# Layernormed input gated by a decaying scan, then quantized two-layer ReLU FFN

A Trainium2 kernel in raw Bass, and a series of changes to it. Each change is traced through the code, then its result is given.

The kernel runs three phases over the batches, each engine following its own in-order program and meeting the others only through counting semaphores. Phase A loads `x` and `ctx_in` into four slots, squares the context on ACT, scans it with `decay_mat` matmuls in `ps` banks 0 to 3, and stores `x2` to DRAM with statistics gathered on DVE and GpSimd, while both weights are turned to integers, transposed in banks 4 to 7 and copied to `w1T` and `w2T`. Phase B reloads `x2`, rounds and transposes it into `xq`, and finds the maxima of the hidden sums. Phase C applies the hidden scales, accumulates the second product in banks 4 to 7 and adds the bias and `x2`. The shapes and the arena assertion give `NF` = 16, `NB` = 32 and `NG` = 8, and `work` and the arena inside `xq` are reused between phases.

## The inputs

The reference program's inputs, by name, type and shape:

~~~text
x: float32 [32, 512, 512]
ctx_1024: float32 [32, 512, 512]
L0_ffn_w1: float32 [2048, 512]
L0_ffn_b1: float32 [2048]
L0_ffn_w2: float32 [512, 2048]
L0_ffn_b2: float32 [512]
~~~

## The kernel

This version passes the check below.

~~~python
from contextlib import ExitStack
import concourse.bass as bass
from concourse import mybir
ALU = mybir.AluOpType
ACT = mybir.ActivationFunctionType
AX = mybir.AxisListType
F32 = mybir.dt.float32
BF16 = mybir.dt.bfloat16
P = 128
BANK = 512
DECAY = 0.9
LN_EPS = 1e-5
Q_EPS = 1e-8
ROUND_POS = 2.0 ** 23
ROUND_ANY = 1.5 * 2.0 ** 23
XS = 4
HQ = 8
HV = 2
HB = 4
KEPT = 4
AHEAD = 2
def wait_count(eng, sem, count):
    if isinstance(count, int) and count <= 0:
        return
    eng.wait_ge(sem, count)
def build(nc, x, ctx_in, w1, b1, w2, b2, out):
    NB, S, D = x.shape
    F = w1.shape[0]
    NI = S // P
    KD = D // P
    NF = F // P
    NU = NB * NI
    ROW = NI * D
    NP2 = NF // 2
    NC = NF - 2 * KEPT
    def spread_over(n, k):
        return [(q + 1) * k // n > q * k // n for q in range(n)]
    kept_b = spread_over(NP2, KEPT)
    order_b = [(NC // 2 + sum(kept_b[:q])) if kept_b[q] else q - sum(kept_b[:q]) for q in range(NP2)]
    kept_c = spread_over(NF, 2 * KEPT)
    order_c = [(NC + sum(kept_c[:q])) if kept_c[q] else q - sum(kept_c[:q]) for q in range(NF)]
    place_c = {f: q for q, f in enumerate(order_c)}
    assert D == BANK and S == BANK and NI == KD == 4 and NF % HQ == 0 and NB % XS == 0
    x_rows = x.rearrange("b (i p) d -> b p i d", p=P)
    ctx_rows = ctx_in.rearrange("b (i p) d -> b p i d", p=P)
    out_rows = out.rearrange("b (i p) d -> b p i d", p=P)
    w1_rows = w1.rearrange("(c p) d -> p c d", p=P)
    w2_rows = w2.rearrange("(k p) f -> p k f", p=P)
    b1_rows = b1.rearrange("(c p) -> c p", p=P)
    b2_rows = b2.rearrange("(k p) -> k p", p=P)
    h_dram = nc.dram_tensor("hidden_scratch", [NB, KEPT, P, 2 * S], F32, kind="Internal").ap()
    x2_dram = nc.dram_tensor("x2_scratch", [NB, P, ROW], F32, kind="Internal").ap()
    with ExitStack() as es:
        def sb(name, shape, dt=F32):
            return es.enter_context(nc.sbuf_tensor(name, shape, dt))
        def sem(name):
            return es.enter_context(nc.semaphore(name))
        xq = sb("xq", [P, NB * KD * S], BF16)
        arena = xq[:, :].bitcast(F32)
        o = NF * D + NF * D // 2
        rs = [arena[:, o + n * ROW:o + (n + 1) * ROW].rearrange("p (i d) -> p i d", i=NI) for n in range(2)]
        o += 2 * ROW
        ct = [arena[:, o + n * ROW:o + (n + 1) * ROW].rearrange("p (i d) -> p i d", i=NI) for n in range(XS)]
        o += XS * ROW
        xt = [arena[:, o + n * ROW:o + (n + 1) * ROW].rearrange("p (i d) -> p i d", i=NI) for n in range(XS)]
        assert o + XS * ROW == NB * KD * S // 2
        w1T = sb("w1T", [P, KD, F], BF16)
        w2T = sb("w2T", [P, NF, D], BF16)
        ident = sb("ident", [P, P])
        ident_b = sb("ident_b", [P, P], BF16)
        ones = sb("ones", [P, P])
        diag = sb("diag", [P, P])
        st1 = sb("st1", [P, XS, NI, 6])
        st2 = sb("st2", [P, XS, NI, 6])
        rowmax = sb("rowmax", [P, XS, NI])
        pw1 = sb("pw1", [P, 8, NI])
        pw2 = sb("pw2", [P, 10, XS * NI])
        half = sb("half", [P, XS * NI])
        neg_half = sb("neg_half", [P, XS * NI])
        per_row = sb("per_row", [P, XS * NI])
        eps = sb("eps", [P, XS * NI])
        mean1 = sb("mean1", [P, XS, NI])
        rstd1 = sb("rstd1", [P, XS, NI])
        mean2 = sb("mean2", [P, NU])
        rstd2 = sb("rstd2", [P, NU])
        zrow = sb("zrow", [P, NU])
        qa = zrow
        qb = sb("qb", [P, NU])
        round_any = sb("round_any", [P, 1])
        wmax = [sb("wmax1", [P, NF]), sb("wmax2", [P, KD])]
        sw = [sb("sw1", [P, NF]), sb("sw2", [P, KD])]
        isw = [sb("isw1", [P, NF]), sb("isw2", [P, KD])]
        brow = sb("brow", [NF, P])
        brow2 = sb("brow2", [KD, P])
        b1c = sb("b1c", [P, NF])
        b2c = sb("b2c", [P, KD])
        rb = pw2
        s1 = sb("s1", [P, 1])
        is1 = sb("is1", [P, 1])
        s2 = sb("s2", [P, 1])
        is2 = sb("is2", [P, 1])
        cmax = sb("cmax", [P, 6])
        cs1 = sb("cs1", [P, NF])
        bq1 = sb("bq1", [P, NF])
        hm = sb("hm", [P, 3, NF])
        hs = sb("hs", [P, NF])
        hb = sb("hb", [P, NF])
        cs2 = sb("cs2", [P, KD])
        bq2 = sb("bq2", [P, KD])
        cs2_bc = sb("cs2_bc", [P, D])
        bq2_bc = sb("bq2_bc", [P, D])
        work = sb("work", [P, 4 * ROW + 2 * D])
        x2t = [work[:, n * ROW:(n + 1) * ROW].rearrange("p (i d) -> p i d", i=NI) for n in range(2)]
        qi = [work[:, (4 + n) * ROW // 2:(5 + n) * ROW // 2].bitcast(BF16).rearrange("p (i d) -> p i d", i=NI) for n in range(2)]
        hkeep = [work[:, 3 * ROW + n * 2 * S:3 * ROW + (n + 1) * 2 * S].rearrange("p (n t) -> p n t", n=2) for n in range(2)]
        hmax = work[:, 4 * ROW:4 * ROW + NB * NF]
        x2c = work[:, 0:ROW].rearrange("p (i d) -> p i d", i=NI)
        hload = [work[:, ROW + n * 2 * S:ROW + (n + 1) * 2 * S].rearrange("p (n t) -> p n t", n=2) for n in range(2)]
        ot = work[:, 2 * ROW:3 * ROW].rearrange("p (i d) -> p i d", i=NI)
        hq = work[:, 3 * ROW:3 * ROW + HQ * S // 2].bitcast(BF16).rearrange("p (n t) -> p n t", n=HQ)
        hv = work[:, 4 * ROW:4 * ROW + HV * S].rearrange("p (n t) -> p n t", n=HV)
        decay_mat = work[:, 4 * ROW:4 * ROW + S]
        diag_cs, diag_bq = ot[:, 0, :], ot[:, 1, :]
        w_stage = [arena[:, 0:NF * D], work[:, 0:4 * ROW]]
        w_int_rows = arena[:, NF * D:NF * D + NF * D // 2].bitcast(BF16)
        decays, impulse = xt[XS - 1][:, 0, :], xt[XS - 1][:, 1, :]
        ps = es.enter_context(nc.psum_tensor("ps", [P, 8, BANK], F32))
        consts_ready = sem("consts_ready")
        gp_step = sem("gp_step")
        ln1_step = sem("ln1_step")
        ln2_step = sem("ln2_step")
        dve_step = sem("dve_step")
        x_loaded = [sem(f"x_loaded{n}") for n in range(XS)]
        ctx_loaded = [sem(f"ctx_loaded{n}") for n in range(XS)]
        ctx_squared = sem("ctx_squared")
        scan_ready = sem("scan_ready")
        scan_scaled = sem("scan_scaled")
        stats1_in = sem("stats1_in")
        stats1_ready = sem("stats1_ready")
        prod_done = sem("prod_done")
        x2_done = sem("x2_done")
        stats2_in = sem("stats2_in")
        stats2_ready = sem("stats2_ready")
        x2_stored = [sem(f"x2_stored{n}") for n in range(XS)]
        w_loaded = [sem(f"w_loaded{n}") for n in range(2)]
        b_loaded = sem("b_loaded")
        w_scale = sem("w_scale")
        w_int = sem("w_int")
        w_turned = sem("w_turned")
        w_kept = sem("w_kept")
        b_turned = sem("b_turned")
        b_kept = sem("b_kept")
        diag_ready = sem("diag_ready")
        spread_ready = sem("spread_ready")
        q_scales = sem("q_scales")
        x2_loaded = [sem(f"x2_loaded{n}") for n in range(2)]
        x_scaled = sem("x_scaled")
        x_int = sem("x_int")
        x_turned = sem("x_turned")
        xq_kept = sem("xq_kept")
        hid_ready = sem("hid_ready")
        hid_maxed = sem("hid_maxed")
        h_scales = sem("h_scales")
        h_ready = sem("h_ready")
        h_scaled = sem("h_scaled")
        h_int = sem("h_int")
        acc_ready = sem("acc_ready")
        acc_read = sem("acc_read")
        out_scales = sem("out_scales")
        hq_used = sem("hq_used")
        h_copied = sem("h_copied")
        h_stored = [sem(f"h_stored{n}") for n in range(2)]
        h_loaded = [sem(f"h_loaded{n}") for n in range(2)]
        x2c_loaded = sem("x2c_loaded")
        bias_added = sem("bias_added")
        out_ready = sem("out_ready")
        out_stored = sem("out_stored")
        NG = NB // XS
        STRAIGHT = AHEAD * XS
        block = es.enter_context(nc.Block())
        def batches(eng, step):
            for j in range(STRAIGHT):
                step(j, j % XS, j // XS)
            with eng.Fori(AHEAD, NG) as g:
                for n in range(XS):
                    step(g * XS + n, n, g)
        def pairs(eng, step, straight=1):
            for t in range(2 * straight):
                step(t, t % 2, t // 2)
            with eng.Fori(straight, NB // 2) as g:
                for n in range(2):
                    step(g * 2 + n, n, g)
        def singles(eng, step, straight=1):
            for b in range(straight):
                step(b)
            with eng.Fori(straight, NB) as b:
                step(b)
        def is_first(j, n=1):
            return isinstance(j, int) and j < n
        def weight_pieces(j):
            at = {2: (0, 0), 3: (0, 2), 5: (1, 0), 6: (1, 2)}.get(j) if isinstance(j, int) else None
            return [(at[0], at[1]), (at[0], at[1] + 1)] if at else []
        def tp_banks(n):
            return ps[:, 4 + 2 * n:6 + 2 * n, :].rearrange("p n e -> p (n e)").bitcast(BF16)
        @block.sync
        def _(sp):
            def store_x2(j, n):
                sp.wait_ge(x2_done, (j + 1) * NI)
                sp.dma_start(x2_dram[bass.ds(j, 1)].rearrange("b p m -> (b p) m"),
                             xt[n].rearrange("p i d -> p (i d)")).then_inc(x2_stored[n], 16)
            def phase_a(j, n, g):
                if isinstance(j, int) and j == XS - 1:
                    sp.wait_ge(dve_step, 1)
                if not is_first(j, XS):
                    sp.wait_ge(x2_stored[n], g * 16)
                sp.dma_start(xt[n], x_rows[bass.ds(j, 1)].rearrange("b p i d -> (b p) i d")).then_inc(x_loaded[n], 16)
                wait_count(sp, scan_ready, (j - XS + 1) * NI)
                sp.dma_start(ct[n], ctx_rows[bass.ds(j, 1)].rearrange("b p i d -> (b p) i d")).then_inc(ctx_loaded[n], 16)
                if isinstance(j, int) and j == 1:
                    sp.dma_start(w_stage[0].rearrange("p (c d) -> p c d", c=NF), w1_rows).then_inc(w_loaded[0], 16)
                if isinstance(j, int) and j == 2:
                    sp.dma_start(brow[:, :], b1_rows).then_inc(b_loaded, 16)
                    sp.dma_start(brow2[:, :], b2_rows).then_inc(b_loaded, 16)
                if isinstance(j, int) and j == 4:
                    sp.dma_start(w_stage[1].rearrange("p (k f) -> p k f", k=KD), w2_rows).then_inc(w_loaded[1], 16)
                if not is_first(j, 2):
                    store_x2(j - 2, (n - 2) % XS)
            batches(sp, phase_a)
            store_x2(NB - 2, XS - 2)
            store_x2(NB - 1, XS - 1)
            for n in range(XS):
                sp.wait_ge(x2_stored[n], 16 * NG)
            def store_kept(b, k):
                sp.wait_ge(h_copied, b * KEPT + k + 1)
                sp.dma_start(h_dram[bass.ds(b, 1), k].rearrange("b p m -> (b p) m"),
                             hkeep[k % 2].rearrange("p n t -> p (n t)")).then_inc(h_stored[k % 2], 16)
            def phase_b(t, n, g):
                if is_first(t):
                    sp.wait_ge(w_turned, 16)
                wait_count(sp, x_int, t - 1)
                sp.dma_start(x2t[n].rearrange("p i d -> p (i d)"),
                             x2_dram[bass.ds(t, 1)].rearrange("b p m -> (b p) m")).then_inc(x2_loaded[n], 16)
                if not is_first(t, 3):
                    for k in range(KEPT):
                        store_kept(t - 3, k)
            pairs(sp, phase_b, straight=2)
            for b in range(NB - 3, NB):
                for k in range(KEPT):
                    store_kept(b, k)
            for n in range(2):
                sp.wait_ge(h_stored[n], 16 * NB * KEPT // 2)
            def load_kept(b, k):
                if k >= 2:
                    sp.wait_ge(h_scaled, b * NF + place_c[NC + 2 * (k - 2) + 1] + 1)
                else:
                    wait_count(sp, h_scaled, (b - 1) * NF + place_c[NC + 2 * (k - 2 + KEPT) + 1] + 1)
                sp.dma_start(hload[k % 2].rearrange("p n t -> p (n t)"),
                             h_dram[bass.ds(b, 1), k].rearrange("b p m -> (b p) m")).then_inc(h_loaded[k % 2], 16)
            def store_out(b):
                sp.wait_ge(out_ready, (b + 1) * NI)
                sp.dma_start(out_rows[bass.ds(b, 1)].rearrange("b p i d -> (b p) i d"), x2c).then_inc(out_stored, 16)
            def phase_c(b):
                for k in range(KEPT - 1):
                    load_kept(b, k)
                if not is_first(b):
                    store_out(b - 1)
                load_kept(b, KEPT - 1)
                wait_count(sp, out_stored, b * 16)
                sp.dma_start(x2c.rearrange("p i d -> p (i d)"),
                             x2_dram[bass.ds(b, 1)].rearrange("b p m -> (b p) m")).then_inc(x2c_loaded, 16)
            singles(sp, phase_c)
            store_out(NB - 1)
            sp.wait_ge(out_stored, 16 * NB)
        @block.gpsimd
        def _(gp):
            gp.memset(round_any[:, :], ROUND_ANY)
            gp.memset(half[:, :], 0.5)
            gp.memset(per_row[:, :], 1.0 / D)
            gp.memset(eps[:, :], LN_EPS)
            gp.memset(ones[:, :], 1.0)
            gp.memset(decays, DECAY)
            gp.memset(neg_half[:, :], -0.5)
            gp.memset(impulse, 0.0)
            gp.memset(ident[:, :], 0.0)
            gp.memset(ident_b[:, :], 0.0).then_inc(gp_step, 1)
            gp.wait_ge(gp_step, 1)
            for m, w in ((impulse, S), (ident[:, :], P), (ident_b[:, :], P)):
                last = gp.affine_select(out=m, in_=m, compare_op=ALU.not_equal, fill=1.0, base=0,
                                        pattern=[[-1, w]], channel_multiplier=1)
            last.then_inc(consts_ready, 1)
            def row_stats(pw, st, mean, done, base):
                n = st.shape[1]
                me, mo, ve, vo = (st[:, :, k] for k in (1, 4, 2, 5))
                t = [pw[:, k, :] for k in range(8)]
                gp.tensor_tensor(t[0], me, mo, ALU.add)
                gp.tensor_tensor(t[1], ve, vo, ALU.add)
                gp.tensor_tensor(t[2], me, mo, ALU.subtract).then_inc(done, 1)
                gp.wait_ge(done, base + 1)
                gp.tensor_tensor(mean, t[0], half[:, 0:n], ALU.mult)
                gp.tensor_tensor(t[3], t[1], per_row[:, 0:n], ALU.mult)
                gp.tensor_tensor(t[4], t[2], half[:, 0:n], ALU.mult).then_inc(done, 1)
                gp.wait_ge(done, base + 2)
                gp.tensor_tensor(t[5], t[3], eps[:, 0:n], ALU.add)
                gp.tensor_tensor(t[6], t[4], t[4], ALU.mult).then_inc(done, 1)
                gp.wait_ge(done, base + 3)
                gp.tensor_tensor(t[7], t[5], t[6], ALU.add).then_inc(done, 1)
                return t[7]
            def second_stats(g):
                cols = bass.ds(g * (XS * NI), XS * NI)
                wait_count(gp, stats2_ready, g)
                gp.wait_ge(stats2_in, (g + 1) * XS)
                mean = pw2[:, 8, :]
                var = row_stats(pw2, st2[:, :, :, :].rearrange("p n i k -> p (n i) k"), mean, ln2_step, g * 4)
                gp.wait_ge(ln2_step, g * 4 + 4)
                gp.tensor_tensor(pw2[:, 9, :], var, var, ALU.add)
                gp.tensor_tensor(rstd2[:, cols], var, neg_half[:, :], ALU.pow)
                gp.tensor_tensor(mean2[:, cols], pw2[:, 0, :], half[:, :], ALU.mult)
                gp.tensor_tensor(zrow[:, cols], rowmax[:, :, :].rearrange("p n i -> p (n i)"), mean, ALU.subtract).then_inc(stats2_ready, 1)
            def int_weights(w, k):
                if k == 0:
                    gp.wait_ge(w_scale, w + 1)
                rows = (NF, KD)[w] // 4
                quarter = w_stage[w][:, k * 4 * D:(k + 1) * 4 * D]
                for c in range(rows):
                    row = quarter.rearrange("p (c d) -> p c d", c=rows)[:, c, :]
                    last = gp.tensor_scalar(row, row, isw[w][:, k * rows + c:k * rows + c + 1], ROUND_ANY, ALU.mult, ALU.add)
                last.then_inc(gp_step, 1)
                gp.wait_ge(gp_step, 2 + 4 * w + k)
                if w == 1:
                    gp.wait_ge(w_turned, 2 * k + 2)
                gp.tensor_scalar(w_int_rows[:, k * 4 * D:(k + 1) * 4 * D], quarter, 1.0, -ROUND_ANY, ALU.mult, ALU.add).then_inc(w_int, 1)
            def phase_a(j, n, g):
                wait_count(gp, stats1_ready, j)
                gp.wait_ge(stats1_in, j + 1)
                var = row_stats(pw1, st1[:, n], mean1[:, n, :], ln1_step, j * 4)
                gp.wait_ge(ln1_step, j * 4 + 4)
                gp.tensor_tensor(rstd1[:, n, :], var, neg_half[:, 0:NI], ALU.pow).then_inc(stats1_ready, 1)
                if n == 0 and not is_first(j, XS):
                    second_stats(g - 1)
                for w, k in weight_pieces(j):
                    int_weights(w, k)
            batches(gp, phase_a)
            second_stats(NG - 1)
        @block.scalar
        def _(act):
            def scale_scan(j, n):
                act.wait_ge(stats1_ready, j + 1)
                for i in range(NI):
                    act.wait_ge(scan_ready, j * NI + i + 1)
                    wait_count(act, x2_done, (j - 2) * NI + i + 1)
                    act.activation(rs[n % 2][:, i, :], ps[:, i, :], ACT.Copy, scale=rstd1[:, n, i:i + 1]).then_inc(scan_scaled, 1)
            def keep_weights(w, k):
                if (w, k) == (0, 0):
                    act.wait_ge(b_turned, 1)
                    act.activation(b1c[:, :], ps[:, 7, 0:NF], ACT.Copy)
                    act.activation(b2c[:, :], ps[:, 7, NF:NF + KD], ACT.Copy).then_inc(b_kept, 1)
                for h in range(2):
                    act.wait_ge(w_turned, 8 * w + 2 * k + h + 1)
                    bank = ps[:, 4 + (2 * k + h) % 4, :].bitcast(BF16)
                    if w == 0:
                        act.activation(w1T[:, 2 * h:2 * h + 2, k * 4 * P:(k + 1) * 4 * P], bank.rearrange("p (a f) -> p a f", a=2),
                                       ACT.Copy).then_inc(w_kept, 1)
                    else:
                        act.activation(w2T[:, 8 * h:8 * h + 8, k * P:(k + 1) * P], bank.rearrange("p (a f) -> p a f", a=8),
                                       ACT.Copy).then_inc(w_kept, 1)
            def phase_a(j, n, g):
                act.wait_ge(ctx_loaded[n], (g + 1) * 16)
                act.activation(ct[n], ct[n], ACT.Square).then_inc(ctx_squared, 1)
                if not is_first(j):
                    scale_scan(j - 1, (n - 1) % XS)
                if isinstance(j, int):
                    for w, k in weight_pieces(j - 1):
                        keep_weights(w, k)
            batches(act, phase_a)
            scale_scan(NB - 1, XS - 1)
            def keep_sums(b, places):
                for q in places:
                    if kept_b[q]:
                        k = order_b[q] - NC // 2
                        act.wait_ge(hid_ready, b * NP2 + q + 1)
                        if k >= 2:
                            qf = order_b.index(NC // 2 + k - 2)
                            act.wait_ge(hid_maxed, b * NP2 + qf + 1)
                            act.wait_ge(h_stored[k % 2], b * (8 * KEPT) + 16 * (k // 2))
                        elif not is_first(b):
                            qf = order_b.index(NC // 2 + k - 2 + KEPT)
                            act.wait_ge(hid_maxed, (b - 1) * NP2 + qf + 1)
                            act.wait_ge(h_stored[k % 2], b * (8 * KEPT))
                        act.activation(hkeep[k % 2], ps[:, 2 * (q % 2):2 * (q % 2) + 2, :], ACT.Copy).then_inc(h_copied, 1)
            def phase_b(t, n, g):
                for i in range(NI):
                    if not is_first(t, 2):
                        keep_sums(t - 2, range(i * NP2 // NI, (i + 1) * NP2 // NI))
                    if i == 0:
                        act.wait_ge(x2_loaded[n], (g + 1) * 16)
                    if i == 0 and is_first(t):
                        act.wait_ge(q_scales, 1)
                    u = t * NI + i
                    last = act.activation(x2t[n][:, i, :], x2t[n][:, i, :], ACT.Relu, bias=qb[:, bass.ds(u, 1)], scale=qa[:, bass.ds(u, 1)])
                last.then_inc(x_scaled, 1)
            pairs(act, phase_b, straight=2)
            keep_sums(NB - 2, range(NP2))
            keep_sums(NB - 1, range(NP2))
            act.wait_ge(h_scales, 1)
            def phase_c(b):
                for q, f in enumerate(order_c):
                    wait_count(act, h_int, b * NF + q - HV + 1)
                    if kept_c[q]:
                        k, half_of = divmod(f - NC, 2)
                        act.wait_ge(h_loaded[k % 2], b * (8 * KEPT) + 16 * (k // 2 + 1))
                        src = hload[k % 2][:, half_of, :]
                    else:
                        act.wait_ge(h_ready, b * NC + f + 1)
                        src = ps[:, f % HB, :]
                    act.activation(hv[:, q % HV, :], src, ACT.Relu, bias=hb[:, f:f + 1], scale=hs[:, f:f + 1]).then_inc(h_scaled, 1)
            singles(act, phase_c)
        @block.vector
        def _(dve):
            chained = [0]
            def link(ins):
                chained[0] += 1
                ins.then_inc(dve_step, 1)
                dve.wait_ge(dve_step, chained[0])
            dve.wait_ge(consts_ready, 1)
            link(dve.tensor_tensor_scan(decay_mat, decays, impulse, 0.0, ALU.mult, ALU.add))
            def weights(w):
                rows = (NF, KD)[w]
                dve.wait_ge(w_loaded[w], 16)
                link(dve.tensor_reduce(wmax[w][:, :], w_stage[w].rearrange("p (c d) -> p c d", c=rows), AX.X, ALU.max,
                                       apply_absolute_value=True))
                link(dve.tensor_scalar(sw[w][:, :], wmax[w][:, :], Q_EPS, 1.0 / 127.0, ALU.max, ALU.mult))
                dve.reciprocal(isw[w][:, :], sw[w][:, :]).then_inc(w_scale, 1)
            def make_x2(j, n, g):
                dve.wait_ge(stats1_ready, j + 1)
                def product(i):
                    dve.wait_ge(scan_scaled, j * NI + i + 1)
                    dve.scalar_tensor_tensor(rs[n % 2][:, i, :], xt[n][:, i, :], mean1[:, n, i:i + 1], rs[n % 2][:, i, :],
                                             ALU.subtract, ALU.mult).then_inc(prod_done, 1)
                def stats(i):
                    dve.wait_ge(x2_done, j * NI + i + 1)
                    return dve.bn_stats(st2[:, n, i, :], xt[n][:, i, :])
                def add(i):
                    dve.tensor_tensor_reduce(xt[n][:, i, :], rs[n % 2][:, i, :], xt[n][:, i, :], 1.0, -3.0e38, ALU.add, ALU.max,
                                             rowmax[:, n, i:i + 1]).then_inc(x2_done, 1)
                product(0)
                if n == 0:
                    wait_count(dve, stats2_ready, g)
                product(1)
                dve.wait_ge(prod_done, j * NI + 1)
                product(2)
                add(0)
                dve.wait_ge(prod_done, j * NI + 2)
                product(3)
                add(1)
                dve.wait_ge(prod_done, j * NI + 3)
                stats(0)
                add(2)
                dve.wait_ge(prod_done, j * NI + 4)
                stats(1)
                add(3)
                stats(2)
                stats(3).then_inc(stats2_in, 1)
            def phase_a(j, n, g):
                dve.wait_ge(x_loaded[n], (g + 1) * 16)
                for i in range(NI):
                    last = dve.bn_stats(st1[:, n, i, :], xt[n][:, i, :])
                last.then_inc(stats1_in, 1)
                if not is_first(j):
                    make_x2(j - 1, (n - 1) % XS, g - 1 if n == 0 else g)
                if isinstance(j, int) and j in (1, 4):
                    weights(j // 4)
            batches(dve, phase_a)
            make_x2(NB - 1, XS - 1, NG - 1)
            def over_partitions(col, spread):
                dve.tensor_scalar(diag[:, :], ident[:, :], col, None, ALU.mult).then_inc(diag_ready, 1)
                dve.wait_ge(spread_ready, spread)
                link(dve.tensor_reduce(cmax[:, 1:2], ps[:, 4, 0:P], AX.X, ALU.max))
            def round_bias(b, cs, bq):
                w = b.shape[1]
                t = [rb[:, k, 0:w] for k in range(10)]
                link(dve.reciprocal(t[0], cs))
                link(dve.tensor_tensor(t[1], b, t[0], ALU.mult))
                link(dve.tensor_scalar(t[2], t[1], -ROUND_POS, ROUND_POS, ALU.max, ALU.min))
                link(dve.tensor_scalar(t[3], t[2], 0.0, ROUND_POS, ALU.max, ALU.add))
                link(dve.tensor_scalar(t[4], t[3], ROUND_POS, None, ALU.subtract))
                link(dve.tensor_scalar(t[5], t[2], 0.0, ROUND_POS, ALU.min, ALU.subtract))
                link(dve.tensor_scalar(t[6], t[5], ROUND_POS, None, ALU.add))
                link(dve.tensor_tensor(t[7], t[1], t[2], ALU.subtract))
                link(dve.tensor_tensor(t[8], t[4], t[6], ALU.add))
                link(dve.tensor_tensor(t[9], t[8], t[7], ALU.add))
                link(dve.tensor_tensor(bq, t[9], cs, ALU.mult))
            dve.wait_ge(stats2_ready, NG)
            link(dve.tensor_tensor(zrow[:, :], zrow[:, :], rstd2[:, :], ALU.mult))
            link(dve.tensor_reduce(cmax[:, 0:1], zrow[:, :], AX.X, ALU.max))
            over_partitions(cmax[:, 0:1], 1)
            link(dve.tensor_scalar(s1[:, :], cmax[:, 1:2], Q_EPS, 1.0 / 255.0, ALU.max, ALU.mult))
            link(dve.reciprocal(is1[:, :], s1[:, :]))
            link(dve.tensor_scalar(qa[:, :], rstd2[:, :], is1[:, 0:1], None, ALU.mult))
            dve.scalar_tensor_tensor(qb[:, :], mean2[:, :], -1.0, qa[:, :], ALU.mult, ALU.mult).then_inc(q_scales, 1)
            link(dve.tensor_scalar(cs1[:, :], sw[0][:, :], s1[:, 0:1], None, ALU.mult))
            dve.wait_ge(b_kept, 1)
            round_bias(b1c[:, :], cs1[:, :], bq1[:, :])
            def hidden_max(b, places):
                for q in places:
                    if kept_b[q]:
                        k = order_b[q] - NC // 2
                        dve.wait_ge(h_copied, b * KEPT + k + 1)
                        sums = hkeep[k % 2]
                    else:
                        dve.wait_ge(hid_ready, b * NP2 + q + 1)
                        sums = ps[:, 2 * (q % 2):2 * (q % 2) + 2, :]
                    dve.tensor_reduce(hmax[:, bass.ds(b * NF + 2 * order_b[q], 2)], sums, AX.X, ALU.max).then_inc(hid_maxed, 1)
            def keep_xq(b, n):
                if is_first(b):
                    for m in range(XS):
                        dve.wait_ge(x2_stored[m], 16 * NG)
                dve.wait_ge(x_turned, b + 1)
                dve.tensor_copy(xq[:, bass.ds(b * (KD * S), KD * S)], tp_banks(n)).then_inc(xq_kept, 1)
            def round_x(b, n):
                dve.wait_ge(x_scaled, b + 1)
                wait_count(dve, x_turned, b - 1)
                dve.tensor_scalar(qi[n], x2t[n], ROUND_POS, ROUND_POS, ALU.add, ALU.subtract).then_inc(x_int, 1)
            half_way = NP2 // 2 - 1 if kept_b[NP2 // 2 - 1] else NP2 // 2
            def phase_b(t, n, g):
                if not is_first(t, 2):
                    hidden_max(t - 2, range(1))
                if not is_first(t):
                    round_x(t - 1, 1 - n)
                if not is_first(t, 2):
                    hidden_max(t - 2, range(1, half_way))
                if not is_first(t):
                    keep_xq(t - 1, 1 - n)
                if not is_first(t, 2):
                    hidden_max(t - 2, range(half_way, NP2))
            pairs(dve, phase_b)
            hidden_max(NB - 2, range(1))
            round_x(NB - 1, 1)
            hidden_max(NB - 2, range(1, half_way))
            keep_xq(NB - 1, 1)
            hidden_max(NB - 2, range(half_way, NP2))
            hidden_max(NB - 1, range(NP2))
            dve.wait_ge(hid_maxed, NB * NP2)
            link(dve.tensor_reduce(hm[:, 0, :], hmax.rearrange("p (b f) -> p f b", f=NF), AX.X, ALU.max))
            link(dve.tensor_tensor(hm[:, 1, :], hm[:, 0, :], cs1[:, :], ALU.mult))
            link(dve.tensor_tensor(hm[:, 2, :], hm[:, 1, :], bq1[:, :], ALU.add))
            link(dve.tensor_reduce(cmax[:, 2:3], hm[:, 2, :], AX.X, ALU.max))
            link(dve.tensor_scalar(cmax[:, 3:4], cmax[:, 2:3], 0.0, None, ALU.max))
            over_partitions(cmax[:, 3:4], 2)
            link(dve.tensor_scalar(s2[:, :], cmax[:, 1:2], Q_EPS, 1.0 / 255.0, ALU.max, ALU.mult))
            link(dve.reciprocal(is2[:, :], s2[:, :]))
            dve.tensor_scalar(hs[:, :], cs1[:, :], is2[:, 0:1], None, ALU.mult)
            dve.tensor_scalar(hb[:, :], bq1[:, :], is2[:, 0:1], None, ALU.mult).then_inc(h_scales, 1)
            link(dve.tensor_scalar(cs2[:, :], sw[1][:, :], s2[:, 0:1], None, ALU.mult))
            round_bias(b2c[:, :], cs2[:, :], bq2[:, :])
            for k in range(KD):
                dve.tensor_scalar(diag_cs[:, k * P:(k + 1) * P], ident[:, :], cs2[:, k:k + 1], None, ALU.mult)
                last = dve.tensor_scalar(diag_bq[:, k * P:(k + 1) * P], ident[:, :], bq2[:, k:k + 1], None, ALU.mult)
            last.then_inc(diag_ready, 1)
            dve.wait_ge(spread_ready, 3)
            dve.tensor_copy(cs2_bc[:, :], ps[:, 5, :])
            dve.tensor_copy(bq2_bc[:, :], ps[:, 6, :]).then_inc(out_scales, 1)
            dve.wait_ge(out_scales, 1)
            for n in range(2):
                dve.wait_ge(h_stored[n], 16 * NB * KEPT // 2)
            def scale_out(b):
                for i in range(NI):
                    dve.wait_ge(acc_ready, b * NI + i + 1)
                    wait_count(dve, out_ready, (b - 1) * NI + i + 1)
                    dve.tensor_tensor(ot[:, i, :], ps[:, 4 + i, :], cs2_bc[:, :], ALU.mult).then_inc(acc_read, 1)
            def add_bias(b, i):
                dve.wait_ge(x2c_loaded, (b + 1) * 16)
                dve.tensor_tensor(x2c[:, i, :], x2c[:, i, :], bq2_bc[:, :], ALU.add).then_inc(bias_added, 1)
            def add_out(b, i):
                dve.wait_ge(bias_added, b * NI + i + 1)
                dve.wait_ge(acc_read, b * NI + i + 1)
                dve.tensor_tensor(x2c[:, i, :], x2c[:, i, :], ot[:, i, :], ALU.add).then_inc(out_ready, 1)
            def phase_c(b):
                for q in range(NF):
                    if q == NI - 1 and not is_first(b):
                        scale_out(b - 1)
                    if NI <= q < 2 * NI and not is_first(b):
                        add_out(b - 1, q - NI)
                    dve.wait_ge(h_scaled, b * NF + q + 1)
                    if q < HQ - 1:
                        wait_count(dve, hq_used, (b - 1) * (NF - 1) + q + HQ + 1)
                    elif q == HQ - 1:
                        wait_count(dve, acc_ready, b * NI)
                    else:
                        dve.wait_ge(hq_used, b * (NF - 1) + q - HQ + 1)
                    dve.tensor_scalar(hq[:, q % HQ, :], hv[:, q % HV, :], ROUND_POS, ROUND_POS, ALU.add, ALU.subtract).then_inc(h_int, 1)
                for i in range(NI):
                    add_bias(b, i)
            singles(dve, phase_c, straight=2)
            scale_out(NB - 1)
            for i in range(NI):
                add_out(NB - 1, i)
        @block.tensor
        def _(pe):
            def turn_weights(w, k):
                pe.wait_ge(w_int, 4 * w + k + 1)
                if (w, k) == (0, 0):
                    pe.wait_ge(b_loaded, 32)
                    pe.transpose(ps[:, 7, 0:NF], brow[:, :], ident[0:NF, 0:NF])
                    pe.transpose(ps[:, 7, NF:NF + KD], brow2[:, :], ident[0:KD, 0:KD]).then_inc(b_turned, 1)
                    pe.wait_ge(b_kept, 1)
                for h in range(2):
                    wait_count(pe, w_kept, 8 * w + 2 * k + h - 3)
                    bank = ps[:, 4 + (2 * k + h) % 4, :].bitcast(BF16)
                    for n in range(8):
                        if w == 0:
                            at = k * 4 * D + (n % 4) * D + (2 * h + n // 4) * P
                        else:
                            at = k * F + (8 * h + n) * P
                        last = pe.transpose(bank[:, n * P:(n + 1) * P], w_int_rows[:, at:at + P], ident_b[:, :])
                    last.then_inc(w_turned, 1)
            def phase_a(j, n, g):
                pe.wait_ge(ctx_squared, j + 1)
                if is_first(j):
                    pe.wait_ge(dve_step, 1)
                for i in range(NI):
                    wait_count(pe, scan_scaled, (j - 1) * NI + i + 1)
                    for k in range(i + 1):
                        last = pe.matmul(ps[:, i, :], decay_mat[:, (i - k) * P:(i - k + 1) * P], ct[n][:, k, :],
                                         start=(k == 0), stop=(k == i))
                    last.then_inc(scan_ready, 1)
                for w, k in weight_pieces(j - 1 if isinstance(j, int) else None):
                    turn_weights(w, k)
            batches(pe, phase_a)
            def spread(turn):
                pe.wait_ge(diag_ready, turn)
                pe.matmul(ps[:, 4, 0:P], ones[:, :], diag[:, :], start=True, stop=True).then_inc(spread_ready, 1)
            spread(1)
            def first_product(bank, b, f):
                for k in range(KD):
                    last = pe.matmul(ps[:, bank, :], w1T[:, k, f * P:(f + 1) * P], xq[:, bass.ds(b * (KD * S) + k * S, S)],
                                     start=(k == 0), stop=(k == KD - 1))
                return last
            def hidden(b, q):
                if q == 0:
                    pe.wait_ge(xq_kept, b + 1)
                if q >= 2:
                    before, bb = q - 2, b
                else:
                    before, bb = q - 2 + NP2, b - 1
                if not is_first(bb, 0):
                    if kept_b[before]:
                        pe.wait_ge(h_copied, bb * KEPT + order_b[before] - NC // 2 + 1)
                    else:
                        pe.wait_ge(hid_maxed, bb * NP2 + before + 1)
                first_product(2 * (q % 2), b, 2 * order_b[q])
                first_product(2 * (q % 2) + 1, b, 2 * order_b[q] + 1).then_inc(hid_ready, 1)
            def turn_x(b, n):
                pe.wait_ge(x_int, b + 1)
                wait_count(pe, xq_kept, b - 1)
                for k in range(KD):
                    for i in range(NI):
                        last = pe.transpose(tp_banks(n)[:, k * S + i * P:k * S + (i + 1) * P], qi[n][:, i, k * P:(k + 1) * P], ident_b[:, :])
                last.then_inc(x_turned, 1)
            def phase_b(t, n, g):
                if not is_first(t, 2):
                    for q in range(NP2 // 2):
                        hidden(t - 2, q)
                if not is_first(t):
                    turn_x(t - 1, 1 - n)
                if not is_first(t, 2):
                    for q in range(NP2 // 2, NP2):
                        hidden(t - 2, q)
            pairs(pe, phase_b, straight=2)
            for q in range(NP2 // 2):
                hidden(NB - 2, q)
            turn_x(NB - 1, 1)
            for q in range(NP2 // 2, NP2):
                hidden(NB - 2, q)
            for q in range(NP2):
                hidden(NB - 1, q)
            spread(2)
            def hidden_chunk(b, f):
                if f >= HB:
                    pe.wait_ge(h_scaled, b * NF + place_c[f - HB] + 1)
                else:
                    wait_count(pe, h_scaled, (b - 1) * NF + place_c[f - HB + NC] + 1)
                first_product(f % HB, b, f).then_inc(h_ready, 1)
            def second_product(b, q):
                pe.wait_ge(h_int, b * NF + q + 1)
                for i in range(NI):
                    if q == 0:
                        wait_count(pe, acc_read, (b - 1) * NI + i + 1)
                    last = pe.matmul(ps[:, 4 + i, :], hq[:, q % HQ, i * P:(i + 1) * P], w2T[:, order_c[q], :],
                                     start=(q == 0), stop=(q == NF - 1))
                    if q == NF - 1:
                        last.then_inc(acc_ready, 1)
                if q < NF - 1:
                    last.then_inc(hq_used, 1)
            LAG = 4
            GAP = 2
            def phase_c(b):
                per = -(-NF // NC)
                late = [(-1, q) for q in range(NF - LAG, NF)]
                own = [(0, q) for q in range(NF - LAG)]
                for f in range(NC):
                    hidden_chunk(b, f)
                    if is_first(b) and f == HB - 1:
                        pe.wait_ge(diag_ready, 3)
                        pe.matmul(ps[:, 5, :], ones[:, :], diag_cs, start=True, stop=True)
                        pe.matmul(ps[:, 6, :], ones[:, :], diag_bq, start=True, stop=True).then_inc(spread_ready, 1)
                        pe.wait_ge(out_scales, 1)
                    if late:
                        for _, q in late[:per]:
                            if not is_first(b):
                                second_product(b - 1, q)
                        late = late[per:]
                        left = GAP
                    elif left > 1:
                        left -= 1
                    else:
                        for _, q in own[:per]:
                            second_product(b, q)
                        own = own[per:]
                for _, q in own:
                    second_product(b, q)
            pe.wait_ge(hid_maxed, NB * NP2)
            singles(pe, phase_c)
            for q in range(NF - LAG, NF):
                second_product(NB - 1, q)
_INS = ["x", "ctx_1024", "L0_ffn_w1", "L0_ffn_b1", "L0_ffn_w2", "L0_ffn_b2"]
def kernel(**inputs):
    import numpy as _np
    import concourse.bacc as _bacc
    from concourse import mybir as _mybir
    from concourse.bass_utils import run_bass_kernel_spmd as _run
    nc = _bacc.Bacc("TRN2", target_bir_lowering=False, num_devices=1)
    arrays, args = {}, []
    for name in _INS:
        a = _np.ascontiguousarray(inputs[name])
        arrays[f"in_{name}_dram"] = a
        args.append(nc.dram_tensor(f"in_{name}_dram", a.shape, _mybir.dt.from_np(a.dtype), kind="ExternalInput").ap())
    shape = arrays["in_x_dram"].shape
    args.append(nc.dram_tensor("out_0_dram", shape, _mybir.dt.float32, kind="ExternalOutput").ap())
    build(nc, *args)
    r = _run(nc, [arrays], core_ids=[0])
    return r.results[0]["out_0_dram"]
~~~

## The check

Each version is built for the chip and then run in the instruction-level simulator with its race detector on. The run must end, and the outputs must be finite and agree with the reference within bounds. A version can fail by a data race (a PSUM bank conflict among them), a semaphore race, a deadlock, NaN or inf, wrong values, a read of memory that it has not written, or a refusal by the build. The simulator fills memory that was never written with NaN and refuses most reads of bytes that still belong to an earlier tile.

## Change 1, to the kernel above

~~~diff
--- before.py
+++ after.py
@@ -140,6 +140,7 @@
         prod_done = sem("prod_done")
         x2_done = sem("x2_done")
         stats2_in = sem("stats2_in")
+        stats2_used = sem("stats2_used")
         stats2_ready = sem("stats2_ready")
         x2_stored = [sem(f"x2_stored{n}") for n in range(XS)]
         w_loaded = [sem(f"w_loaded{n}") for n in range(2)]
@@ -313,9 +314,9 @@
                 var = row_stats(pw2, st2[:, :, :, :].rearrange("p n i k -> p (n i) k"), mean, ln2_step, g * 4)
                 gp.wait_ge(ln2_step, g * 4 + 4)
                 gp.tensor_tensor(pw2[:, 9, :], var, var, ALU.add)
-                gp.tensor_tensor(rstd2[:, cols], var, neg_half[:, :], ALU.pow)
+                gp.tensor_tensor(zrow[:, cols], rowmax[:, :, :].rearrange("p n i -> p (n i)"), mean, ALU.subtract).then_inc(stats2_used, 1)
                 gp.tensor_tensor(mean2[:, cols], pw2[:, 0, :], half[:, :], ALU.mult)
-                gp.tensor_tensor(zrow[:, cols], rowmax[:, :, :].rearrange("p n i -> p (n i)"), mean, ALU.subtract).then_inc(stats2_ready, 1)
+                gp.tensor_tensor(rstd2[:, cols], var, neg_half[:, :], ALU.pow).then_inc(stats2_ready, 1)
             def int_weights(w, k):
                 if k == 0:
                     gp.wait_ge(w_scale, w + 1)
~~~

The change reorders the last operations of `second_stats`, so that `zrow` is written first and increments a new semaphore `stats2_used`, and `rstd2` is written last and increments `stats2_ready`. Two things are to be checked: whether `stats2_ready` still implies that `zrow`, `mean2` and `rstd2` are all written, and whether `rowmax` and `st2` are fully read before `make_x2` overwrites them for the next group.

`second_stats` issues `zrow`, `mean2` and `rstd2` in that order on GpSimd, all behind `gp.wait_ge(ln2_step, g * 4 + 4)`, and none reads another's output. The last carries `then_inc(stats2_ready, 1)`. The Trainium skill's GPSIMD page says that a Q7 core starts an instruction after finishing its own share of the one before, and that an instruction completes when all eight cores have drained their writes. When `rstd2` completes, every core has therefore finished `zrow` and `mean2`. Eight groups give eight increments, so `dve.wait_ge(stats2_ready, NG)` covers all three arrays.

`st2` is read by the first operations of `row_stats`, whose `ln2_step` increments GpSimd awaits before `zrow`. `rowmax` is read only by the `zrow` operation. In `make_x2`, `wait_count(dve, stats2_ready, g)` at `n == 0` precedes `add(0)`, which writes `rowmax`, and `stats(0)`, which writes `st2`. The g-th increment comes from `second_stats(g - 1)`, after both reads. Slots 1 to 3 follow on DVE's FIFO queue. No line waits on `stats2_used`, so it releases nothing.

Verdict: it passes the check.

Result: the version passed the check.

## Change 2, to the kernel above

~~~diff
--- before.py
+++ after.py
@@ -580,6 +580,8 @@
                         scale_out(b - 1)
                     if NI <= q < 2 * NI and not is_first(b):
                         add_out(b - 1, q - NI)
+                    if q >= NF - NI:
+                        add_bias(b, q - NF + NI)
                     dve.wait_ge(h_scaled, b * NF + q + 1)
                     if q < HQ - 1:
                         wait_count(dve, hq_used, (b - 1) * (NF - 1) + q + HQ + 1)
@@ -588,8 +590,6 @@
                     else:
                         dve.wait_ge(hq_used, b * (NF - 1) + q - HQ + 1)
                     dve.tensor_scalar(hq[:, q % HQ, :], hv[:, q % HV, :], ROUND_POS, ROUND_POS, ALU.add, ALU.subtract).then_inc(h_int, 1)
-                for i in range(NI):
-                    add_bias(b, i)
             singles(dve, phase_c, straight=2)
             scale_out(NB - 1)
             for i in range(NI):
~~~

The change moves the four `add_bias` calls of a batch from after the loop over `q` to its last `NI` steps, each ahead of that step's `h_scaled` wait. Two things are to be checked: whether the `x2c` load can complete without any `h_int` increment that DVE issues after `add_bias`, and whether `add_bias` writes `x2c` only after the previous batch's `store_out` has read it.

`NF` is 16, so `add_bias(b, 0)` now stands at q = 12, after DVE has issued `h_int` increments up to 16b + 12. On sync, the `x2c` load follows `load_kept(b, 3)`, which waits for `h_scaled` at 16b + `place_c[11]` + 1 = 16b + 8. ACT's step q = 7 supplies that count and needs `h_int` at 16b + 6. The load also follows `store_out(b - 1)`, whose `out_ready` of 4b comes from the `add_out` calls at q = 4 to 7. Everything the load needs from DVE is issued before q = 12, so the wait on `x2c_loaded` closes no circle with the increments of steps 12 to 15.

`add_bias` still begins with `dve.wait_ge(x2c_loaded, (b + 1) * 16)`. Sync issues that load after `wait_count(sp, out_stored, b * 16)`, the full count of b stores with one in flight at a time. The write to `x2c` therefore follows the end of `store_out(b - 1)`. `bias_added` still rises four per batch in order of `i`, as `add_out` expects.

Verdict: it passes the check.

Result: the version passed the check.

## Change 3, on top of change 1

~~~diff
--- before.py
+++ after.py
@@ -209,6 +209,9 @@
                 sp.wait_ge(x2_done, (j + 1) * NI)
                 sp.dma_start(x2_dram[bass.ds(j, 1)].rearrange("b p m -> (b p) m"),
                              xt[n].rearrange("p i d -> p (i d)")).then_inc(x2_stored[n], 16)
+            def load_x2(t, n):
+                sp.dma_start(x2t[n].rearrange("p i d -> p (i d)"),
+                             x2_dram[bass.ds(t, 1)].rearrange("b p m -> (b p) m")).then_inc(x2_loaded[n], 16)
             def phase_a(j, n, g):
                 if isinstance(j, int) and j == XS - 1:
                     sp.wait_ge(dve_step, 1)
@@ -227,6 +230,9 @@
                 if not is_first(j, 2):
                     store_x2(j - 2, (n - 2) % XS)
             batches(sp, phase_a)
+            sp.wait_ge(w_int, 8)
+            for t in range(2):
+                load_x2(t, t)
             store_x2(NB - 2, XS - 2)
             store_x2(NB - 1, XS - 1)
             for n in range(XS):
@@ -236,11 +242,9 @@
                 sp.dma_start(h_dram[bass.ds(b, 1), k].rearrange("b p m -> (b p) m"),
                              hkeep[k % 2].rearrange("p n t -> p (n t)")).then_inc(h_stored[k % 2], 16)
             def phase_b(t, n, g):
-                if is_first(t):
-                    sp.wait_ge(w_turned, 16)
-                wait_count(sp, x_int, t - 1)
-                sp.dma_start(x2t[n].rearrange("p i d -> p (i d)"),
-                             x2_dram[bass.ds(t, 1)].rearrange("b p m -> (b p) m")).then_inc(x2_loaded[n], 16)
+                if not is_first(t, 2):
+                    sp.wait_ge(x_int, t - 1)
+                    load_x2(t, n)
                 if not is_first(t, 3):
                     for k in range(KEPT):
                         store_kept(t - 3, k)
@@ -370,10 +374,12 @@
                 if not is_first(j):
                     scale_scan(j - 1, (n - 1) % XS)
                 if isinstance(j, int):
-                    for w, k in weight_pieces(j - 1):
+                    for w, k in weight_pieces(j - 2):
                         keep_weights(w, k)
             batches(act, phase_a)
             scale_scan(NB - 1, XS - 1)
+            for w, k in weight_pieces(STRAIGHT - 2) + weight_pieces(STRAIGHT - 1):
+                keep_weights(w, k)
             def keep_sums(b, places):
                 for q in places:
                     if kept_b[q]:
@@ -444,9 +450,9 @@
                     dve.tensor_tensor_reduce(xt[n][:, i, :], rs[n % 2][:, i, :], xt[n][:, i, :], 1.0, -3.0e38, ALU.add, ALU.max,
                                              rowmax[:, n, i:i + 1]).then_inc(x2_done, 1)
                 product(0)
+                product(1)
                 if n == 0:
-                    wait_count(dve, stats2_ready, g)
-                product(1)
+                    wait_count(dve, stats2_used, g)
                 dve.wait_ge(prod_done, j * NI + 1)
                 product(2)
                 add(0)
@@ -624,9 +630,11 @@
                         last = pe.matmul(ps[:, i, :], decay_mat[:, (i - k) * P:(i - k + 1) * P], ct[n][:, k, :],
                                          start=(k == 0), stop=(k == i))
                     last.then_inc(scan_ready, 1)
-                for w, k in weight_pieces(j - 1 if isinstance(j, int) else None):
+                for w, k in weight_pieces(j - 2 if isinstance(j, int) else None):
                     turn_weights(w, k)
             batches(pe, phase_a)
+            for w, k in weight_pieces(STRAIGHT - 2) + weight_pieces(STRAIGHT - 1):
+                turn_weights(w, k)
             def spread(turn):
                 pe.wait_ge(diag_ready, turn)
                 pe.matmul(ps[:, 4, 0:P], ones[:, :], diag[:, :], start=True, stop=True).then_inc(spread_ready, 1)
~~~

The change loads the first two `x2t` batches earlier, runs `turn_weights` and `keep_weights` one batch later with a tail after `batches`, and waits on `stats2_used` after `product(1)`. Two things are to be checked: whether the early `load_x2` finds its `x2_dram` batches stored and `w_stage[1]` consumed, and whether `keep_weights(1, 2)` has read `ps` bank 4 before `spread(1)` writes it.

For j = 4 and 5, sync waits for `x2_stored[0]` and `x2_stored[1]` at 16, each the full count of that slot's single store. Batches 0 and 1 are thus in `x2_dram` before the early loads. `x2t` lies inside `w_stage[1]`; `w_int` rises once per piece on the operation reading that quarter, so 8 includes all four pieces of w = 1. The loads find both conditions met.

`STRAIGHT` is 8, so `weight_pieces(j - 2)` ends at index 5 in `batches`, and (1, 2) and (1, 3) fall to the tails. ACT's tail follows `scale_scan(NB - 1, XS - 1)`. There `keep_weights(1, 2)` with h = 0 reads bank 4 and raises `w_kept` to 13. PE's strongest wait on it, in `turn_weights(1, 3)`, is 8 + 6 + 1 - 3 = 12. `spread(1)` then waits only for `diag_ready`, which descends from `stats2_ready` 8, `make_x2(31)` and `scan_scaled` 128. ACT makes that last increment before its tail copies. PE's write of `ps[:, 4, 0:P]` is unordered against the bank 4 read, and can also replace the weights before they reach `w2T`.

Verdict: it fails with a data race.

Result: the version failed with a data race.

~~~text
PsumBankConflict: PSUM bank conflict (core 0): PE WRITE(ps) and the earlier Activation READ(ps) both use PSUM bank 4, partitions 0-31, and nothing orders them: the earlier instruction is Activation instruction #175 and engine PE is only synchronized with Activation instructions through #174. Two engines may not access one 2048-byte PSUM bank within the same 32-partition quadrant at the same time, reads included and whether or not their bytes overlap (here partitions 0-127 on Activation and 0-127 on PE): the bank is one single-ported RAM per partition and the hardware does not arbitrate. On trn2 the NEFF runs to completion and NRT reports TRAINIUM_NC_ERROR_TYPE_PSUM_COLLISION (NRT_EXEC_COMPLETED_WITH_ERR, code 1004), a colliding read can return corrupted data and a colliding Activation or DVE write is mostly dropped; measured for every pairing of a PE write, an Activation read or write and a DVE read or write in one block, clean across quadrants and across banks. Order the two with a semaphore wait, or put them on different banks. (neuron-cc's scheduler fences such pairs, in a pass concourse does not run; Tile serializes the accesses to each PSUM bank.)
[cut]
~~~
